# A change to a kernel

A Trainium2 kernel in raw Bass. Each change is traced through the code before it is run; then its result is given, and at the end why.

## The inputs

From the reference program:

~~~python
kernel_name = 'mk_decoder_preln_d1_seqx_r2_0d7545'
~~~

The reference program's inputs, by name, type and shape:

~~~text
x: float32 [16, 256, 512]
ctx_1024: float32 [16, 256, 512]
fside_BxSxS2_0: float32 [16, 256, 256]
L0_attn_Wr: float32 [1024, 512]
L0_attn_br: float32 [1024]
L0_attn_Wk: float32 [1024, 512]
L0_attn_bk: float32 [1024]
L0_attn_Wv: float32 [1024, 512]
L0_attn_bv: float32 [1024]
L0_attn_Wo: float32 [512, 1024]
L0_attn_bo: float32 [512]
L0_attn_time_decay: float32 [1024]
L0_attn_U: float32 [1024]
L0_xattn_Wq: float32 [512, 512]
L0_xattn_bq: float32 [512]
L0_xattn_Wk: float32 [512, 512]
L0_xattn_bk: float32 [512]
L0_xattn_Wv: float32 [512, 512]
L0_xattn_bv: float32 [512]
L0_xattn_Wo: float32 [512, 512]
L0_xattn_bo: float32 [512]
L0_ffn_W_r: float32 [512, 512]
L0_ffn_W_k: float32 [512, 512]
L0_ffn_W_v: float32 [512, 512]
L0_ffn_mu_r: float32 [512]
L0_ffn_mu_k: float32 [512]
~~~

## The kernel

This version passes the check below. Parts that the changes do not touch are left out, as marked.

~~~python
import math
from contextlib import ExitStack
import concourse.bass as bass
from concourse import mybir
F32 = mybir.dt.float32
F32R = mybir.dt.float32r
ALU = mybir.AluOpType
ACT = mybir.ActivationFunctionType
AX = mybir.AxisListType
P = 128
B, T, C = 16, 256, 512
BT = 2
# ... lines 13 to 15 left out
KC = C // P
H = 1024
HC = H // P
# ... lines 19 to 22 left out
SIG_CAP = 2.0 ** 60
# ... lines 24 to 26 left out
def wait(eng, sem, value):
    if not isinstance(value, int) or value > 0:
        eng.wait_ge(sem, value)
def over_tiles(eng, body, tail=1):
# ... lines 31 to 35 left out
def is_first(i):
    return isinstance(i, int) and i == 0
def is_last(i):
    return isinstance(i, int) and i == NT - 1
def tile_of(dram, i):
    if isinstance(i, int):
        return dram[i * BT:(i + 1) * BT].rearrange("b (h p) c -> p (b h) c", p=P)
    return dram[bass.ds(i * BT, BT)].rearrange("b (h p) c -> p (b h) c", p=P)
def three(pe, out, pairs, before=None):
# ... lines 45 to 52 left out
def fold(pe, sh, a, b, banks, chunks, before=None):
    for e in chunks:
# ... lines 55 to 57 left out
        for j in (1, 0, 3, 2):
            if e == 0 and before:
                before(j)
            cols = slice(j * P, (j + 1) * P)
# ... lines 62 to 66 left out
class Shared:
    def __init__(self, nc, ctx):
        def sb(name, shape):
            return ctx.enter_context(nc.sbuf_tensor(name, shape, F32))
        self.nc, self.slot_base = nc, -(-nc.sbuf_base // 32) * 32
        sb("slots", [P, 14, KC, C])
        self.fold_raw = {m: self.slot("b_raw_" + m, F32, 2 * j) for j, m in enumerate(("wq", "wk", "wv", "wo"))}
        self.ffn_raw = {m: self.slot("c_raw_" + m, F32, 2 * j) for j, m in enumerate("rkv")}
        self.ffn_lo = {m: self.slot(f"c_w{m}_lo", F32R, 2 * j) for j, m in enumerate("rkv")}
        self.ffn_hi = {m: self.slot(f"c_w{m}_hi", F32R, j) for m, j in (("r", 6), ("k", 10), ("v", 11))}
        self.xt = nc.alloc_sbuf_tensor_at("c_xt", [P, KC, BT, T + 1], F32, offset=self.slot_base + 8 * KC * C * 4)
        self.diff = self.slot("c_diff", F32, 1)
        self.mixed = {m: self.slot("c_mixed_" + m, F32, j) for m, j in (("r", 3), ("k", 5))}
        self.mr_hi, self.mr_lo = self.slot("c_mixed_r_hi", F32R, 12), self.slot("c_mixed_r_lo", F32R, 13)
# ... lines 81 to 85 left out
        self.id_sb = sb("ident_sb", [P, P])
        self.xin, self.xres = sb("xin", [P, SUB, C]), sb("xres", [P, SUB, C])
        self.bcol = sb("bcol", [P, 3, KC])
        self.out_row = sb("out_row", [P, C])
        self.mu_sb = sb("mu_sb", [P, 2, KC])
        self.stats, self.mv = sb("stats", [P, SUB, 6]), sb("mv", [P, SUB, 2])
        self.rstd, self.half, self.eps = sb("rstd", [P, SUB]), sb("half", [P, SUB]), sb("eps", [P, SUB])
        self.x1_stored, self.x2_stored = (ctx.enter_context(nc.semaphore(n)) for n in ("x1_stored", "x2_stored"))
        self.bank = [ctx.enter_context(nc.psum_tensor(f"bank{j}", [P, N], F32)) for j in range(8)]
        self.bias_folded = ctx.enter_context(nc.semaphore("bias_folded"))
        self.fold_hi = {m: self.slot(f"b_{m}_hi", F32R, j) for m, j in (("wq", 12), ("wk", 13), ("wv", 10), ("wo", 11))}
        self.fold_lo = {m: self.slot(f"b_{m}_lo", F32R, 2 * j) for j, m in enumerate(("wq", "wk", "wv", "wo"))}
        self.fold_high, self.wq_rest, self.wk_rest, self.fold_done, self.bias_left = (
            ctx.enter_context(nc.semaphore(n)) for n in ("fold_high", "wq_rest", "wk_rest", "fold_done", "bias_left"))
        self.qb = sb("qb", [P, KC])
        self.k_or_row = sb("k_or_row", [P, BT * (T + 2)])
        self.rk_row = self.k_or_row[:, 0:C]
        self.bqk = sb("bqk", [P, 1])
        self.bwide = self.slot("bwide", F32, 8)
# ... lines 105 to 108 left out
        self.x2_in = ctx.enter_context(nc.semaphore("x2_in"))
    def slot(self, name, dt, j, n=1):
        return self.nc.alloc_sbuf_tensor_at(name, [P, n * KC, C], dt,
                                             offset=self.slot_base + j * KC * C * 4)
def attention_pass(nc, sh, x, w_kvr, wo_t, cols, bo_b, trem, scanmask, ident, x1, cross):
    with ExitStack() as ctx:
        def sb(name, shape, dt=F32):
            return ctx.enter_context(nc.sbuf_tensor("a_" + name, shape, dt))
        def sem(name):
            return ctx.enter_context(nc.semaphore("a_" + name))
# ... lines 119 to 125 stand in the diff
        xt_lo = (sh.slot("a_xt_lo", F32R, 13), sb("xu_lo", [P, KC, N], F32R))
        bo_sb, trem_sb, mask_sb = sb("bo", [P, C]), sb("trem", [P, T]), sb("mask", [P, BT * (T + 1)])
        col = sb("col", [P, 5, HC])
        nbr, buk, negw = (sb(n, [P, HC]) for n in ("nbr", "buk", "negw"))
        shift, nmr = sb("shift", [P, 1]), sb("nmr", [P, SUB])
        eu, euv, yy = (sb(n, [P, BT, T]) for n in ("eu", "euv", "yy"))
        ee, ss, sv = (sb(n, [P, BT * (T + 1)]) for n in ("ee", "ss", "sv"))
        y_hi, y_lo = sb("y_hi", [P, 2, N], F32R), sb("y_lo", [P, 2, N], F32R)
        two = lambda a: a[:, :].rearrange("p (b t) -> p b t", b=BT)
        ee3, ss3, sv3 = two(ee), two(ss), two(sv)
        u3 = sh.k_or_row[:, 0:BT * (T + 1)].rearrange("p (b t) -> p b t", b=BT)
        flat = lambda a: a[:, :, :].rearrange("p b t -> p (b t)")
        ps = {m: sh.bank[j][:, :].rearrange("p (b t) -> p b t", b=BT) for j, m in enumerate(WM)}
        work, acc = sh.bank[3], sh.bank[4:]
        work3 = work[:, :].rearrange("p (b t) -> p b t", b=BT)
        def turn_bank(i, k):
# ... lines 142 to 148 stand in the diff
        mixed = {m: sem("mixed_" + m) for m in WM}
        edge_k, edge_v = sem("edge_k"), sem("edge_v")
        eu_exp, e_exp, r_exp, ln_done, rc_done, yhi_done, xhi_done, whi_done, normed = (
            sem(n) for n in ("eu_exp", "e_exp", "r_exp", "ln_done", "rc_done", "yhi_done", "xhi_done", "whi_done",
                             "normed"))
        arg_done, eu_clip, e_clip, ev_done, euv_done, s_scan, sv_scan, t_done, d_done, q_done, rd_done, y_done = (
            sem(n) for n in ("arg_done", "eu_clip", "e_clip", "ev_done", "euv_done", "s_scan", "sv_scan", "t_done",
                             "d_done", "q_done", "rd_done", "y_done"))
        xlo_done, st_done, mv_done, res_done, setup = (
            sem(n) for n in ("xlo_done", "st_done", "mv_done", "res_done", "setup"))
        bwide_done, dots_done = sem("bwide_done"), sem("dots_done")
        b_done, a_done, ylo_done, veps_done, nmean_done, rstd_made, rstd_done, bo_added, consts_set = (
# ... lines 161 to 174 stand in the diff
                body(i, 1)
                body(i + 1, 0)
            body(NT - 1, 1)
        block = ctx.enter_context(nc.Block())
        @block.sync
# ... lines 180 to 198 stand in the diff
                sp.wait_ge(res_done, i * SUB)
                sp.dma_start(tile_of(x1, i - 1), xres[:, :, :]).then_inc(stored, 16)
                sp.wait_ge(stored, i * 16)
                sp.dma_start(xres[:, :, :], tile_of(x, i)).then_inc(res_in, 16)
            for i in (NT - 1, NT):
                sp.wait_ge(res_done, i * SUB)
                sp.dma_start(tile_of(x1, i - 1), xres[:, :, :]).then_inc(stored, 16)
                if i < NT:
                    sp.wait_ge(stored, i * 16)
                    sp.dma_start(xres[:, :, :], tile_of(x, i)).then_inc(res_in, 16)
                    for m in WM:
                        sp.wait_ge(proj[m], i * HC + KC)
                    for m in ("wq", "wk", "wv", "wo"):
                        sp.dma_start(sh.fold_raw[m][:, :, :], cross[m]).then_inc(sh.fold_in, 16)
                    sp.wait_ge(turned, NT * KC)
                    sp.dma_start(xin[:, :, :], tile_of(x1, 0)).then_inc(sh.x1_in, 16)
# ... lines 215 to 217 left out
        def _(pe):
            te = nc.tensor
            def turn(i, k):
                wait(pe, normed, i * SUB + SUB)
                if not is_first(i):
                    wait(pe, xlo_done, i * KC + k)
                    wait(pe, y_done, (i - 1) * HC + 3 + k)
                for s in range(SUB):
                    last = te.transpose(turn_bank(i, k)[:, s * P:(s + 1) * P], xin[:, s, k * P:(k + 1) * P],
                                        id_sb[:, :])
                last.then_inc(turned, 1)
# ... lines 229 to 231 left out
            def project(m, i, par, c):
                g = i * HC + c
                def split(k):
                    wait(pe, xlo_done, i * KC + k + 1)
                if is_first(i):
                    pe.wait_ge(wlo_done[m], c + 1)
                wait(pe, {"k": arg_done, "v": ev_done, "r": d_done}[m], g)
                three(te, flat(ps[m]), [operands(m, par, c, k) for k in range(KC)],
                      split if c == 0 and m == "k" else None).then_inc(proj[m], 1)
            def output(i, c):
                g = i * HC + c
                if is_first(i):
                    pe.wait_ge(wlo_done["o"], c + 1)
# ... lines 245 to 263 left out
            raw = sh.fold_raw
            pe.wait_ge(consts_in, 16 * NCONST)
            for k in range(KC):
                turn(0, k)
            def body(i, par):
                for c in range(HC):
                    for m in WM:
# ... lines 271 to 273 left out
                    if is_last(i) and c == HC - 1:
# ... lines 275 to 277 left out
                        bias_product(sh.bank[0][:, :], lambda e: wide(2, e),
                                     lambda e: raw["wk"][:, e, :]).then_inc(sh.bias_folded, 1)
                    if c >= LAG:
                        output(i, c - LAG)
                    elif not is_first(i):
                        output(i - 1, HC + c - LAG)
            in_pairs(pe, body)
            pe.wait_ge(ev_done, LAST)
            bias_product(sh.bank[1][:, :], lambda e: wide(0, e),
                         lambda e: raw["wq"][:, e, :]).then_inc(sh.bias_folded, 1)
            output(NT - 1, HC - 2)
            pe.wait_ge(dots_done, 1 + KC)
            one = mask_sb[:, 1:2]
            te.matmul(sh.bank[0][:, 0:1], wide(3, 0), one, start=True, stop=True).then_inc(sh.bias_folded, 1)
            pe.wait_ge(d_done, LAST)
            bias_product(sh.bank[2][:, :], lambda e: wide(1, e),
                         lambda e: raw["wo"][:, e, :]).then_inc(sh.bias_folded, 1)
# ... lines 295 to 299 left out
            fold(te, sh, "wq", "wk", sh.bank, (0,), bank_left)
            output(NT - 1, HC - 1)
            fold(te, sh, "wq", "wk", sh.bank, range(1, KC)).then_inc(sh.fold_done, 1)
        @block.scalar
        def _(act):
# ... lines 305 to 312 stand in the diff
                              scale=rstd[:, s:s + 1]).then_inc(normed, 1)
            def xt_high(i, par, k):
                wait(act, turned, i * KC + k + 1)
                if not is_first(i):
                    wait(act, proj["r"], (i - 1) * HC)
                sc.activation(xt_hi[par][:, k, :], turn_bank(i, k)[:, :], ACT.Copy).then_inc(xhi_done, 1)
            def leave(m, g):
                if m == "k":
                    wait(act, mixed["r"], g)
                    wait(act, r_exp, 2 * g)
# ... lines 323 to 328 left out
                sc.activation(u3[:, :, 1:], ps[m][:, :, :], ACT.Copy, scale=MIX[m]).then_inc(left[m], 1)
            def edge(m, g, done):
                act.wait_ge(mixed[m], g + 1)
                sc.activation(ps[m][:, :, T - 1:T], u3[:, :, T - 1:T], ACT.Copy).then_inc(done, 1)
            def exp_u(g, c):
# ... lines 334 to 336 left out
                sc.activation(eu[:, :, :], ps["k"][:, :, :], ACT.Exp, bias=buk[:, c:c + 1]).then_inc(eu_exp, 1)
            def exp_e(g, c):
                act.wait_ge(arg_done, g + 1)
                sc.activation(ee3[:, :, 1:], ee3[:, :, 1:], ACT.Exp, bias=col[:, 1, c:c + 1]).then_inc(e_exp, 1)
            def exp_r(g, c):
                act.wait_ge(mixed["r"], g + 1)
                sc.activation(ps["r"][:, :, 0:T - 1], ps["r"][:, :, 0:T - 1], ACT.Exp, bias=nbr[:, c:c + 1],
# ... lines 344 to 349 stand in the diff
                wait(act, xlo_done, evicted)
                sc.activation(work3[:, :, :], ss3[:, :, 0:T], ACT.Ln, scale=2.0 ** -LN_SHIFT).then_inc(ln_done, 1)
            def first_reciprocal(g):
                act.wait_ge(ln_done, g + 1)
                sc.activation(work3[:, :, :], work3[:, :, :], ACT.Exp, scale=-1.0,
                              bias=shift[:, 0:1]).then_inc(rc_done, 1)
            def y_high(g, c):
                act.wait_ge(y_done, g + 1)
                wait(act, wo_done, g - 1)
                sc.activation(y_hi[:, c % 2, :], flat(yy), ACT.Copy).then_inc(yhi_done, 1)
            for s in range(SUB):
                normalise(0, s)
            for n in range(4):
# ... lines 363 to 368 stand in the diff
                for c in range(HC):
# ... lines 370 to 378 stand in the diff
                    edge("k", g, edge_k)
                    exp_u(g, c)
                    leave("v", g)
                    exp_e(g, c)
                    if back:
# ... lines 384 to 389 stand in the diff
                    exp_r(g, c)
                    k = c - 3
                    if 0 <= k < KC and ahead:
                        xt_high(i + 1, 1 - par, k)
                        log_d(g, (i + 1) * KC + k + 1)
                    else:
                        log_d(g, 0)
            def fold_split_high(e, a, b):
                for m in (a, b):
                    sc.activation(sh.fold_hi[m][:, e, :], sh.fold_raw[m][:, e, :], ACT.Copy).then_inc(sh.fold_high, 1)
# ... lines 400 to 404 left out
            y_high(LAST - 1, HC - 1)
            act.wait_ge(proj["r"], LAST)
            for e in range(KC):
                fold_split_high(e, "wv", "wo")
        @block.vector
        def _(dve):
# ... lines 411 to 417 stand in the diff
                ve.tensor_tensor(xt_lo[par][:, k, :], turn_bank(i, k)[:, :], xt_hi[par][:, k, :].bitcast(F32),
                                 ALU.subtract).then_inc(xlo_done, 1)
            def mix(m, g):
                dve.wait_ge(left[m], g + 1)
                ve.scalar_tensor_tensor(out=ps[m][:, :, 0:T - 1], in0=ps[m][:, :, 1:T], scalar=1.0 - MIX[m],
                                        in1=u3[:, :, 0:T - 1], op0=ALU.mult, op1=ALU.add).then_inc(mixed[m], 1)
            def decayed(g, c):
                dve.wait_ge(eu_exp, g + 1)
                ve.scalar_tensor_tensor(out=ee3[:, :, 1:],
                                        in0=trem_sb[:, :].unsqueeze(1).to_broadcast([P, BT, T]),
                                        scalar=negw[:, c:c + 1], in1=ps["k"][:, :, :],
                                        op0=ALU.mult, op1=ALU.add).then_inc(arg_done, 1)
            def clip(g):
                ve.tensor_scalar(eu[:, :, :], eu[:, :, :], CLIP_LO, CLIP_HI, ALU.max, ALU.min).then_inc(eu_clip, 1)
                dve.wait_ge(e_exp, g + 1)
                ve.tensor_scalar(ee3[:, :, 1:], ee3[:, :, 1:], CLIP_LO, CLIP_HI, ALU.max, ALU.min).then_inc(e_clip, 1)
# ... lines 434 to 458 stand in the diff
                ve.tensor_tensor(sv3[:, :, 0:T], work3[:, :, :], sv3[:, :, 0:T], ALU.mult).then_inc(q_done, 1)
                ve.tensor_tensor(work3[:, :, :], work3[:, :, :], ss3[:, :, 0:T], ALU.mult).then_inc(rd_done, 1)
            def refine(g):
                dve.wait_ge(rd_done, g + 1)
                dve.wait_ge(q_done, g + 1)
                wait(dve, ylo_done, g)
                ve.scalar_tensor_tensor(out=yy[:, :, :], in0=work3[:, :, :], scalar=2.0, in1=sv3[:, :, 0:T],
                                        op0=ALU.subtract, op1=ALU.mult).then_inc(y_done, 1)
            def statistics(i, s):
                if is_first(i):
                    dve.wait_ge(x0_in[s], 16)
                elif s == 0:
                    dve.wait_ge(x_in, i * 16)
                ve.bn_stats(stats[:, s, :], xin[:, s, :]).then_inc(st_done, 1)
# ... lines 473 to 475 left out
            def residual(i, subs):
                if 0 in subs:
                    wait(dve, wo_done, i * HC + HC)
                    wait(dve, bo_added, i + 1)
                for s in subs:
                    ve.tensor_tensor(xres[:, s, :], xres[:, s, :], acc[s][:, :], ALU.subtract).then_inc(res_done, 1)
# ... lines 482 to 484 left out
                statistics(0, s)
            dve.wait_ge(st_done, SUB)
            aggregate(0)
            dve.wait_ge(consts_in, 16 * NCONST)
# ... lines 489 to 496 stand in the diff
                dve.wait_ge(proj["v"], (NT - 1) * HC + KC)
                for j, b in enumerate((1, 2, 0)):
                    ve.tensor_copy(sh.bwide[:, j, :].rearrange("p (k r) -> p k r", k=KC),
                                   sh.bcol[:, b, :].unsqueeze(2).to_broadcast([P, KC, P])
                                   ).then_inc(bwide_done, 1)
                ve.tensor_tensor_reduce(out=sh.bwide[:, 3, C - KC:], in0=sh.bcol[:, 0, :],
                                        in1=sh.bcol[:, 1, :], scale=1.0, scalar=0.0, op0=ALU.mult,
                                        op1=ALU.add, accum_out=sh.bqk[:, 0:1]).then_inc(dots_done, 1)
                dve.wait_ge(dots_done, 1)
                ve.tensor_copy(sh.bwide[:, 3, 0:P], sh.bqk[:, 0:1].to_broadcast([P, P])
                               ).then_inc(bwide_done, 1)
            def body(i, par):
                for c in range(HC):
# ... lines 510 to 518 stand in the diff
                    if c == 1 and ahead:
                        aggregate(i + 1)
                    if back:
                        quotient(g - 1)
# ... lines 523 to 540 stand in the diff
                    if c == 1 and not is_first(i):
                        residual(i - 1, range(SUB))
                    if is_last(i) and c == HC - 2:
                        wide_biases()
            def fold_split_rest(m, e):
# ... lines 546 to 550 left out
            for c in range(KC):
                dve.wait_ge(dots_done, c + 1)
                ve.tensor_tensor_reduce(out=sh.bwide[:, 3, P:2 * P], in0=sh.bank[0][:, c * P:(c + 1) * P],
                                        in1=id_sb[:, :], scale=1.0, scalar=0.0, op0=ALU.mult, op1=ALU.add,
# ... lines 555 to 563 left out
            ve.tensor_tensor(sh.out_row[:, :], sh.out_row[:, :], sh.bank[2][:, :], ALU.add).then_inc(sh.bias_left, 1)
# ... lines 565 to 572 left out
        def _(pool):
            gp = nc.gpsimd
            def rstd_of(i):
                wait(pool, mv_done, i * SUB + SUB)
                wait(pool, normed, i * SUB)
                gp.tensor_tensor(rstd[:, :], mv[:, :, 1], eps[:, :], ALU.add).then_inc(veps_done, 1)
                gp.tensor_scalar(nmr[:, :], mv[:, :, 0], -1.0, None, ALU.mult).then_inc(nmean_done, 1)
                pool.wait_ge(veps_done, i + 1)
                gp.tensor_tensor(rstd[:, :], rstd[:, :], half[:, :], ALU.pow).then_inc(rstd_made, 1)
                pool.wait_ge(nmean_done, i + 1)
                pool.wait_ge(rstd_made, i + 1)
# ... lines 584 to 590 stand in the diff
                pool.wait_ge(s_scan, g + 1)
                gp.tensor_tensor(ss3[:, :, 0:T], ss3[:, :, 0:T], eu[:, :, :], ALU.add).then_inc(b_done, 1)
            def above(g):
                pool.wait_ge(euv_done, g + 1)
                pool.wait_ge(sv_scan, g + 1)
                gp.tensor_tensor(sv3[:, :, 0:T], sv3[:, :, 0:T], euv[:, :, :], ALU.add).then_inc(a_done, 1)
            def y_rest(g, c):
                pool.wait_ge(yhi_done, g + 1)
                gp.tensor_tensor(y_lo[:, c % 2, :], flat(yy), y_hi[:, c % 2, :].bitcast(F32),
                                 ALU.subtract).then_inc(ylo_done, 1)
            def add_bias(i, subs):
                if 0 in subs:
                    pool.wait_ge(res_in, i * 16 + 16)
                for s in subs:
                    last = gp.tensor_tensor(xres[:, s, :], xres[:, s, :], bo_sb[:, :], ALU.add)
                if SUB - 1 in subs:
                    last.then_inc(bo_added, 1)
            gp.memset(half[:, :], -0.5).then_inc(consts_set, 1)
            gp.memset(shift[:, :], -LN_SHIFT * math.log(2.0)).then_inc(consts_set, 1)
# ... lines 610 to 632 stand in the diff
                    add_bias(i, range(SUB))
            def fold_split_rest(m, e):
                pool.wait_ge(sh.fold_high, 2 * KC * (m == "wo") + 2 * e + 2)
                gp.tensor_tensor(sh.fold_lo[m][:, e, :], sh.fold_raw[m][:, e, :], sh.fold_hi[m][:, e, :].bitcast(F32),
                                 ALU.subtract).then_inc(sh.wk_rest, 1)
# ... lines 638 to 640 left out
            y_rest(LAST - 1, HC - 1)
# ... lines 642 to 644 left out
            for e in range(KC):
                fold_split_rest("wo", e)
def cross_pass(nc, sh, x1, ctx_in, ctx_t, fside, x2, ffn):
    with ExitStack() as ctx:
        def sb(name, shape, dt=F32):
            return ctx.enter_context(nc.sbuf_tensor("b_" + name, shape, dt))
        def sem(name):
            return ctx.enter_context(nc.semaphore("b_" + name))
        SCALE = 1.0 / math.sqrt(32.0)
        m_hi, m_lo, l_hi, l_lo, xt_hi, xt_lo = (
            sh.slot("b_" + n, F32R, j) for n, j in (("m_hi", 1), ("m_lo", 3), ("l_hi", 5), ("l_lo", 7),
                                                    ("xt_hi", 10), ("xt_lo", 11)))
        ct, cx = sh.slot("b_ct", F32, 8), sh.slot("b_cx", F32, 9)
        out_row, id_sb, xin, xres, stats, mv, rstd, half, eps = (
            sh.out_row, sh.id_sb, sh.xin, sh.xres, sh.stats, sh.mv, sh.rstd, sh.half, sh.eps)
        qb, rk_row, bqk = sh.qb, sh.rk_row, sh.bqk
        row_product = sb("row_product", [P, C])
        q_hi, q_lo = sh.slot("b_q_hi", F32R, 12), sh.slot("b_q_lo", F32R, 13)
        ct_hi, ct_lo = sb("ct_hi", [P, KC, N], F32R), sb("ct_lo", [P, KC, N], F32R)
        cx_hi, cx_lo = sb("cx_hi", [P, SUB, C], F32R), sb("cx_lo", [P, SUB, C], F32R)
        fs, pr = sb("fs", [P, SUB, T]), sb("pr", [P, SUB, T])
        pt_hi, pt_lo = sb("pt_hi", [P, BT, 2 * T], F32R), sb("pt_lo", [P, BT, 2 * T], F32R)
        pc_hi, pc_lo = sb("pc_hi", [P, KC, N], F32R), sb("pc_lo", [P, KC, N], F32R)
        rq_next, rq, mx, nb, rowsum, rinv = (sb(n, [P, SUB]) for n in ("rq_next", "rq", "mx", "nb", "rowsum",
                                                                      "rinv"))
        bank, acc = sh.bank[:4], sh.bank[4:]
        x_in, res_in, cx_in, ct_in, fs_in = (sem(n) for n in ("x_in", "res_in", "cx_in", "ct_in", "fs_in"))
        stored = sh.x2_stored
        fold_done, fold_left = sh.fold_done, sem("fold_left")
        turned, q_proj, sc_done, pt_done, pc_done, out_done = (
            sem(n) for n in ("turned", "q_proj", "sc_done", "pt_done", "pc_done", "out_done"))
        xhi_done, qhi_done, exp_done, pthi_done, pchi_done, cxhi_done, cthi_done, mlhi_done = (
            sem(n) for n in ("xhi_done", "qhi_done", "exp_done", "pthi_done", "pchi_done", "cxhi_done", "cthi_done",
                             "mlhi_done"))
        xlo_done, qlo_done, sc_left, mx_done, nb_done, rinv_done, ptlo_done, pclo_done, res_done = (
            sem(n) for n in ("xlo_done", "qlo_done", "sc_left", "mx_done", "nb_done", "rinv_done", "ptlo_done",
                             "pclo_done", "res_done"))
        st_done, mv_done, normed, rq_made, rq_moved = (
            sem(n) for n in ("st_done", "mv_done", "normed", "rq_made", "rq_moved"))
        veps_done, rstd_done, bo_added, cxlo_done, ctlo_done = (
            sem(n) for n in ("veps_done", "rstd_done", "bo_added", "cxlo_done", "ctlo_done"))
        fwhi_done = sem("fwhi_done")
# ... lines 687 to 701 left out
        def _(sp):
            sp.dma_start(ct[:, :, :], ct_view(0)).then_inc(ct_in, 16)
            sp.dma_start(fs[:, :, :], fs_view(0)).then_inc(fs_in, 16)
            sp.dma_start(cx[:, :, :], tile_of(ctx_in, 0)).then_inc(cx_in, 16)
            sp.wait_ge(sh.x1_stored, 16 * NT)
            sp.dma_start(xres[:, :, :], tile_of(x1, 0)).then_inc(res_in, 16)
            sp.wait_ge(turned, KC)
            sp.wait_ge(rq_made, SUB)
            sp.dma_start(xin[:, :, :], tile_of(x1, 1)).then_inc(x_in, 16)
            sp.wait_ge(turned, 2 * KC)
            sp.wait_ge(rq_made, 2 * SUB)
            sp.dma_start(xin[:, :, :], tile_of(x1, 2)).then_inc(x_in, 16)
# ... lines 714 to 719 left out
            def body(i):
                more = not is_last(i)
                if more:
                    sp.wait_ge(cxlo_done, (i + 1) * SUB)
                    sp.dma_start(cx[:, :, :], tile_of(ctx_in, i + 1)).then_inc(cx_in, 16)
                    sp.wait_ge(sc_left, i * SUB + SUB)
                    sp.dma_start(fs[:, :, :], fs_view(i + 1)).then_inc(fs_in, 16)
                if not isinstance(i, int) or i <= NT - 3:
# ... lines 728 to 730 left out
                    sp.wait_ge(turned, i * KC + 3 * KC)
                    if isinstance(i, int) and i == NT - 3:
                        sp.dma_start(xin[:, :, :], tile_of(x2, 0)).then_inc(sh.x2_in, 16)
                    else:
                        sp.dma_start(xin[:, :, :], tile_of(x1, i + 3)).then_inc(x_in, 16)
                if is_last(i):
                    sp.wait_ge(sh.ffn_turned, KC)
                    sp.dma_start(xin[:, :, :], tile_of(x2, 1)).then_inc(sh.x2_in, 16)
                sp.wait_ge(res_done, i * SUB + SUB)
                sp.dma_start(tile_of(x2, i), xres[:, :, :]).then_inc(stored, 16)
                if more:
                    sp.wait_ge(stored, i * 16 + 16)
                    sp.dma_start(xres[:, :, :], tile_of(x1, i + 1)).then_inc(res_in, 16)
            over_tiles(sp, body, 3)
        @block.tensor
        def _(pe):
# ... lines 747 to 749 left out
            def turn(i, k):
# ... lines 751 to 761 left out
                last.then_inc(turned, 1)
# ... lines 763 to 778 left out
            def query(i, c):
                early = isinstance(i, int) and i < 2
                def split(k):
# ... lines 782 to 790 left out
                three(te, bank[c % 2][:, :],
                      [((cut(m_hi, k, c), cut(m_lo, k, c)), (xt_hi[:, k, :], xt_lo[:, k, :]))
                       for k in range(KC)], split if c == 0 and early else None).then_inc(q_proj, 1)
            def scores(i, s):
                def split(k):
# ... lines 796 to 807 left out
                three(te, bank[s][:, 0:T],
                      [((cut(q_hi, k, s), cut(q_lo, k, s)), (ct_hi[:, k, keys], ct_lo[:, k, keys]))
                       for k in range(KC)], split if s == 0 and is_first(i) else None).then_inc(sc_done, 1)
# ... lines 811 to 853 left out
            fold(te, sh, "wv", "wo", acc, (KC - 1,)).then_inc(fold_done, 1)
# ... lines 855 to 890 left out
        def _(act):
            sc = nc.scalar
            def x_high(i, k):
                wait(act, turned, i * KC + k + 1)
                sc.activation(xt_hi[:, k, :], turn_bank(i, k)[:, :], ACT.Copy).then_inc(xhi_done, 1)
            def q_high(i, c):
                wait(act, q_proj, i * KC + c + 1)
                sc.activation(q_hi[:, c, :], bank[c % 2][:, :], ACT.Identity, bias=qb[:, c:c + 1]).then_inc(qhi_done, 1)
            def context_high(i, k):
                wait(act, ct_in, i * 16 + 16)
                wait(act, sc_done, i * SUB)
                sc.activation(ct_hi[:, k, :], ct[:, k, :], ACT.Copy).then_inc(cthi_done, 1)
            def context_high2(i, s):
                wait(act, cx_in, i * 16 + 16)
                wait(act, pc_done, i * KC)
                sc.activation(cx_hi[:, s, :], cx[:, s, :], ACT.Copy).then_inc(cxhi_done, 1)
            def ffn_high(m, k):
# ... lines 908 to 910 left out
                sc.activation(ffn_slots(m)[0][:, k, :], ffn_slots(m)[1][:, k, :], ACT.Copy).then_inc(fwhi_done, 1)
# ... lines 912 to 917 left out
            def probs_high(i, b):
                wait(act, pt_done, i * BT + b + 1)
                sc.activation(pt_hi[:, b, :], bank[2 + b][:, :], ACT.Copy).then_inc(pthi_done, 1)
            def pc_high(i, c):
                wait(act, pc_done, i * KC + c + 1)
                sc.activation(pc_hi[:, c, :], bank[c % 2][:, :], ACT.Copy).then_inc(pchi_done, 1)
            def leave_ffn(k):
# ... lines 925 to 927 left out
                sc.activation(sh.xt[:, k, :, 1:], bank[2 + k % 2][:, :].rearrange("p (b t) -> p b t", b=BT),
                              ACT.Copy).then_inc(sh.xt_left, 1)
            def mixed_high_ffn(k):
                act.wait_ge(sh.r_mixed, k + 1)
                act.wait_ge(sc_done, NT * SUB)
                sc.activation(sh.mr_hi[:, k, :], sh.mixed["r"][:, k, :], ACT.Copy).then_inc(sh.r_high, 1)
            def fold_high(n):
                act.wait_ge(fold_done, n // KC + 1)
                dst = (m_hi, l_hi)[n // KC][:, n % KC, :]
                sc.activation(dst, sh.bank[n][:, :], ACT.Copy).then_inc(mlhi_done, 1)
# ... lines 938 to 989 left out
        def _(dve):
            ve = nc.vector
            def rest(out, src, high, done):
                ve.tensor_tensor(out, src, high.bitcast(F32), ALU.subtract).then_inc(done, 1)
# ... lines 994 to 1001 left out
            def score(i, s):
# ... lines 1003 to 1008 left out
                ve.scalar_tensor_tensor(out=pr[:, s, :], in0=bank[s][:, 0:T], scalar=rq[:, s:s + 1],
                                        in1=fs[:, s, :], op0=ALU.add, op1=ALU.add).then_inc(sc_left, 1)
# ... lines 1011 to 1014 left out
                ve.tensor_scalar(nb[:, s:s + 1], mx[:, s:s + 1], -SCALE, None, ALU.mult).then_inc(nb_done, 1)
# ... lines 1016 to 1025 left out
            def residual(i):
# ... lines 1027 to 1029 left out
                for s in range(SUB):
                    ve.scalar_tensor_tensor(out=xres[:, s, :], in0=acc[s][:, :], scalar=rinv[:, s:s + 1],
                                            in1=xres[:, s, :], op0=ALU.mult, op1=ALU.add).then_inc(res_done, 1)
            def statistics(i, subs=range(SUB)):
# ... lines 1034 to 1039 left out
                else:
                    wait(dve, x_in, i * 16)
                for s in subs:
                    ve.bn_stats(stats[:, s, :], xin[:, s, :]).then_inc(st_done, 1)
# ... lines 1044 to 1046 left out
            def normalise(i):
                wait(dve, rstd_done, i + 1)
                for s in range(SUB):
                    ve.tensor_scalar(xin[:, s, :], xin[:, s, :], mv[:, s, 0:1], rstd[:, s:s + 1],
                                     ALU.subtract, ALU.mult).then_inc(normed, 1)
# ... lines 1052 to 1064 left out
            def mix_ffn(k):
# ... lines 1066 to 1073 left out
                ve.scalar_tensor_tensor(out=as_seqs(sh.mixed["r"][:, k, :]), in0=as_seqs(sh.diff[:, k, :]),
                                        scalar=sh.mu_sb[:, 0, k:k + 1], in1=sh.xt[:, k, :, 0:T],
                                        op0=ALU.mult, op1=ALU.add).then_inc(sh.r_mixed, 1)
# ... lines 1077 to 1152 left out
            for s in range(SUB):
                ve.bn_stats(stats[:, s, :], xin[:, s, :]).then_inc(sh.ffn_stats, 1)
        @block.gpsimd
        def _(pool):
            gp = nc.gpsimd
            def rstd_of(i):
                wait(pool, mv_done, i * SUB + SUB)
                wait(pool, normed, i * SUB)
                gp.tensor_tensor(rstd[:, :], mv[:, :, 1], eps[:, :], ALU.add).then_inc(veps_done, 1)
                wait(pool, veps_done, i + 1)
                gp.tensor_tensor(rstd[:, :], rstd[:, :], half[:, :], ALU.pow).then_inc(rstd_done, 1)
# ... lines 1164 to 1177 left out
            def add_bias(i):
                wait(pool, res_in, i * 16 + 16)
# ... lines 1180 to 1191 left out
            def body(i):
# ... lines 1193 to 1197 left out
                if not is_last(i):
                    for s in range(SUB):
                        context_rest2(i + 1, s)
                    if isinstance(i, int) and i == NT - TAIL:
# ... lines 1202 to 1206 left out
                        gp.memset(sh.xt[:, :, :, 0:1], 0.0).then_inc(sh.margin, 1)
            over_tiles(pool, body, TAIL)
def ffn_pass(nc, sh, x2, x3):
    with ExitStack() as ctx:
        def sb(name, shape, dt=F32):
            return ctx.enter_context(nc.sbuf_tensor("c_" + name, shape, dt))
        def sem(name):
            return ctx.enter_context(nc.semaphore("c_" + name))
        WM = "rkv"
        w_hi, w_lo = sh.ffn_hi, sh.ffn_lo
        mu_sb, id_sb, xin, xres, stats, mv, rstd, half, eps = (
# ... lines 1218 to 1226 left out
        x_in, res_in, stored = sh.x2_in, sem("res_in"), sem("stored")
        turned, r_proj, k_proj, v_done = sh.ffn_turned, sh.r_proj, sem("k_proj"), sem("v_done")
        xt_left = sh.xt_left
        e_exp, ln_done, rc_done, relu_done, square_done, khi_done, klo_done = (
            sem(n) for n in ("e_exp", "ln_done", "rc_done", "relu_done", "square_done", "khi_done", "klo_done"))
        diffed = sh.diffed
        mix_done = {"r": sh.r_mixed, "k": sem("mix_done_k")}
        mhi_done = {"r": sh.r_high, "k": sem("mhi_done_k")}
        mlo_done = {"r": sh.r_rest, "k": sem("mlo_done_k")}
        capped, rd_done, newton, gated, res_done, odd_res = (
            sem(n) for n in ("capped", "rd_done", "newton", "gated", "res_done", "odd_res"))
        st_done = sh.ffn_stats
        mv_done, normed, veps_done, rstd_done = (sem(n) for n in ("mv_done", "normed", "veps_done", "rstd_done"))
# ... lines 1240 to 1242 left out
        def _(sp):
            sp.wait_ge(sh.x2_stored, 16 * NT)
            sp.dma_start(xres[:, :, :], tile_of(x2, 0)).then_inc(res_in, 16)
            def body(i):
                if not isinstance(i, int) or i < NT - TAIL:
                    sp.wait_ge(turned, i * KC + 2 * KC)
                    sp.dma_start(xin[:, :, :], tile_of(x2, i + 2)).then_inc(x_in, 16)
                if is_last(i):
                    for s in range(SUB):
# ... lines 1252 to 1255 left out
                        sp.dma_start(tile_of(x3, i)[:, s:s + 1, :], xres[:, s:s + 1, :]).then_inc(stored, 16)
                    sp.wait_ge(stored, (NT - 1 + SUB) * 16)
                else:
                    sp.wait_ge(res_done, i * SUB + SUB)
                    sp.dma_start(tile_of(x3, i), xres[:, :, :]).then_inc(stored, 16)
                    sp.wait_ge(stored, i * 16 + 16)
                    sp.dma_start(xres[:, :, :], tile_of(x2, i + 1)).then_inc(res_in, 16)
            over_tiles(sp, body, TAIL)
        @block.tensor
        def _(pe):
# ... lines 1266 to 1268 left out
            def turn(i, k):
# ... lines 1270 to 1274 left out
                last.then_inc(turned, 1)
# ... lines 1276 to 1285 left out
            def key(i, c):
                def split(k):
# ... lines 1288 to 1292 left out
                three(te, bank[c % 2][:, :],
                      [((cut(w_hi["k"], k, c), cut(w_lo["k"], k, c)), (m_hi["k"][:, k, :], m_lo["k"][:, k, :]))
                       for k in range(KC)], split if c == 0 else None).then_inc(k_proj, 1)
# ... lines 1296 to 1323 left out
        def _(act):
            sc = nc.scalar
            def leave(i, k):
                wait(act, turned, i * KC + k + 1)
                for m in "rk":
                    wait(act, mix_done[m], (i - 1) * KC + k + 1)
                sc.activation(xt[:, k, :, 1:], seqs(bank[2 + k % 2][:, :]), ACT.Copy).then_inc(xt_left, 1)
            def mixed_high(m, i, k):
# ... lines 1332 to 1334 left out
                sc.activation(m_hi[m][:, k, :], mixed[m][:, k, :], ACT.Copy).then_inc(mhi_done[m], 1)
            def exp_r(i, s):
                wait(act, capped, i * SUB + s + 1)
                sc.activation(gate[:, s, :], gate[:, s, :], ACT.Exp, scale=-1.0).then_inc(e_exp, 1)
            def first_reciprocal(i, s):
                wait(act, e_exp, i * SUB + s + 1)
                wait(act, res_done, (i - 1) * SUB + s + 1)
                sc.activation(grec[:, s, :], gate[:, s, :], ACT.Ln, bias=1.0).then_inc(ln_done, 1)
                wait(act, ln_done, i * SUB + s + 1)
                sc.activation(grec[:, s, :], grec[:, s, :], ACT.Exp, scale=-1.0).then_inc(rc_done, 1)
            def relu_square(i, c):
# ... lines 1346 to 1348 left out
                sc.activation(ka[:, c % 2, :], bank[c % 2][:, :], ACT.Relu).then_inc(relu_done, 1)
                wait(act, relu_done, g + 1)
                sc.activation(ka[:, c % 2, :], ka[:, c % 2, :], ACT.Square).then_inc(square_done, 1)
# ... lines 1352 to 1354 left out
                sc.activation(k_hi[:, c, :], ka[:, c % 2, :], ACT.Copy).then_inc(khi_done, 1)
# ... lines 1356 to 1374 left out
        def _(dve):
# ... lines 1376 to 1388 left out
            def mix(m, i, k):
                wait(dve, diffed, i * KC + k + 1)
                wait(dve, mhi_done[m], (i - 1) * KC + k + 1)
                wait(dve, mlo_done[m], (i - 1) * KC + k + 1)
                ve.scalar_tensor_tensor(out=seqs(mixed[m][:, k, :]), in0=seqs(diff[:, k, :]),
                                        scalar=mu_sb[:, "rk".index(m), k:k + 1], in1=xt[:, k, :, 0:T],
                                        op0=ALU.mult, op1=ALU.add).then_inc(mix_done[m], 1)
# ... lines 1396 to 1460 left out
        def _(pool):
            gp = nc.gpsimd
# ... lines 1463 to 1477 left out
            def add(i, subs=range(SUB)):
# ... lines 1479 to 1501 left out
        sh = Shared(nc, ctx)
# ... lines 1503 to 1553 left out
~~~

## The check

Each version is built for the chip and then run in the instruction-level simulator with its race detector on. The run must end, and the outputs must be finite and agree with the reference within bounds. A version can fail by a data race, a semaphore race, a deadlock, NaN or inf, wrong values, a read of memory that it has not written, or a refusal by the build. The simulator fills memory that was never written with NaN and refuses most reads of bytes that still belong to an earlier tile. The race detector takes semaphore waits and drains, with what follows from them, as order. Queue order serves between TensorE's matmuls and transposes, except in the row-tile case below; on another engine it does not order a compute instruction's write after an earlier compute instruction's read, whatever the distance. It also counts as data races, when nothing orders them, two engines on one PSUM bank and 32-partition quadrant, reads included; two matmuls from different row tiles of one tiling mode into one bank and quadrant; and two Pool instructions in which different Q7 cores both read or both write the same 16 partitions, the cores being counted from each operand's start partition. A wait on an engine's compute instruction covers its earlier compute instructions. Most reads of SBUF or PSUM bytes last written under another tensor's name are refused, padding included.

## Change 1, to the kernel above

~~~diff
--- before.py
+++ after.py
@@ -119,7 +119,12 @@
         WM = "kvr"
         w_hi = {m: sh.slot(f"a_w{m}_hi", F32R, 2 * j, 2) for j, m in enumerate(WM)}
         w_lo = {m: sh.slot(f"a_w{m}_lo", F32R, 6 + 2 * j, 2) for j, m in enumerate(WM)}
-        wo_hi, wo_lo = sb("wo_hi", [P, HC, C], F32R), sb("wo_lo", [P, HC, C], F32R)
+        w_raw = {m: sh.slot(f"a_w{m}_raw", F32, 6 + 2 * j, 2) for j, m in enumerate(WM)}
+        wo_base = -(-nc.sbuf_base // 32) * 32
+        sb("wo", [P, 2, HC, C])
+        wo_hi = nc.alloc_sbuf_tensor_at("a_wo_hi", [P, HC, C], F32R, offset=wo_base)
+        wo_lo = nc.alloc_sbuf_tensor_at("a_wo_lo", [P, HC, C], F32R, offset=wo_base + HC * C * 4)
+        wo_raw = nc.alloc_sbuf_tensor_at("a_wo_raw", [P, HC, C], F32, offset=wo_base + HC * C * 4)
         xin, xres, id_sb, stats, mv, rstd, half, eps = (
             sh.xin, sh.xres, sh.id_sb, sh.stats, sh.mv, sh.rstd, sh.half, sh.eps)
         xt_hi = (sh.slot("a_xt_hi", F32R, 12), sb("xu_hi", [P, KC, N], F32R))
@@ -142,7 +147,7 @@
             return acc[k] if is_first(i) else work
         consts_in, x_in, res_in, stored = sem("consts_in"), sem("x_in"), sem("res_in"), sh.x1_stored
         x0_in = [sem(f"x0_in{s}") for s in range(SUB)]
-        stage_in = [sem(f"stage_in{j}") for j in range(4)]
+        chunks_in = [sem(f"chunks_in{j}") for j in range(4)]
         proj = {m: sem("proj_" + m) for m in WM}
         wo_done, turned = sem("wo_done"), sem("turned")
         left = {m: sem("left_" + m) for m in WM}
@@ -161,14 +166,22 @@
             sem(n) for n in ("b_done", "a_done", "ylo_done", "veps_done", "nmean_done", "rstd_made", "rstd_done",
                              "bo_added", "consts_set"))
         wlo_done = {m: sem("wlo_done_" + m) for m in "kvro"}
-        NCONST = 5
-        STAGED = 4 * HC
+        NCONST = 4
+        AHEAD = 2
         LAST = NT * HC
         def piece(n):
             c, m = divmod(n, 4)
             if m == 3:
                 return wo_t[c], wo_hi[:, c, :], wo_lo[:, c, :]
             return w_kvr[WM[m]][c], w_hi[WM[m]][:, c, :], w_lo[WM[m]][:, c, :]
+        def raw(n):
+            c, m = divmod(n, 4)
+            return (wo_raw if m == 3 else w_raw[WM[m]])[:, c, :]
+        def group(c):
+            return c if c < 2 else 2 if c < 4 else 3
+        def wait_piece(eng, n):
+            j = group(n // 4)
+            eng.wait_ge(chunks_in[j], 64 * (1, 1, 2, 4)[j])
         def in_pairs(eng, body):
             body(0, 0)
             with eng.Fori(1, NT - 1, 2) as i:
@@ -180,19 +193,15 @@
         def _(sp):
             for s in range(SUB):
                 sp.dma_start(xin[:, s:s + 1, :], tile_of(x, 0)[:, s:s + 1, :]).then_inc(x0_in[s], 16)
-            for dst, src in ((col[:, :, :], cols), (trem_sb[:, :], trem), (mask_sb[:, :], scanmask),
-                             (id_sb[:, :], ident), (bo_sb[:, :], bo_b)):
+            for dst, src in ((id_sb[:, :], ident), (col[:, :, :], cols), (trem_sb[:, :], trem),
+                             (mask_sb[:, :], scanmask)):
                 sp.dma_start(dst, src).then_inc(consts_in, 16)
-            for n in range(STAGED):
-                if n >= 4:
-                    sp.wait_ge(wlo_done["kvro"[n % 4]], n // 4)
-                sp.dma_start(xres[:, n % 4, :], piece(n)[0]).then_inc(stage_in[n % 4], 16)
-                if n == 7:
-                    sp.wait_ge(turned, KC)
-                    sp.dma_start(xin[:, :, :], tile_of(x, 1)).then_inc(x_in, 16)
-            for m in "kvro":
-                sp.wait_ge(wlo_done[m], HC)
+            for n in range(4 * HC):
+                sp.dma_start(raw(n), piece(n)[0]).then_inc(chunks_in[group(n // 4)], 16)
+            sp.dma_start(bo_sb[:, :], bo_b).then_inc(res_in, 16)
             sp.dma_start(xres[:, :, :], tile_of(x, 0)).then_inc(res_in, 16)
+            sp.wait_ge(turned, KC)
+            sp.dma_start(xin[:, :, :], tile_of(x, 1)).then_inc(x_in, 16)
             with sp.Fori(1, NT - 1) as i:
                 sp.wait_ge(turned, i * KC + KC)
                 sp.dma_start(xin[:, :, :], tile_of(x, i + 1)).then_inc(x_in, 16)
@@ -305,8 +314,8 @@
             sc = nc.scalar
             sc.preload_act_table_set(TABLES)
             def split_high(n):
-                act.wait_ge(stage_in[n % 4], 16 * (n // 4 + 1))
-                sc.activation(piece(n)[1], xres[:, n % 4, :], ACT.Copy).then_inc(whi_done, 1)
+                wait_piece(act, n)
+                sc.activation(piece(n)[1], raw(n), ACT.Copy).then_inc(whi_done, 1)
             def normalise(i, s):
                 act.wait_ge(rstd_done, i + 1)
                 sc.activation(xin[:, s, :], xin[:, s, :], ACT.Identity, bias=nmr[:, s:s + 1],
@@ -344,6 +353,8 @@
                               scale=-1.0).then_inc(r_exp, 1)
                 sc.activation(ps["r"][:, :, T - 1:T], u3[:, :, T - 1:T], ACT.Exp, bias=nbr[:, c:c + 1],
                               scale=-1.0).then_inc(r_exp, 1)
+                act.wait_ge(r_exp, 2 * g + 2)
+                sc.activation(ps["r"][:, :, :], ps["r"][:, :, :], ACT.Identity, bias=1.0).then_inc(t_done, 1)
             def log_d(g, evicted):
                 act.wait_ge(d_done, g + 1)
                 wait(act, y_done, g)
@@ -363,6 +374,8 @@
                 split_high(n)
             for k in range(KC):
                 xt_high(0, 0, k)
+            for n in range(4, 4 * AHEAD):
+                split_high(n)
             act.wait_ge(setup, 4)
             act.wait_ge(consts_set, 3)
             def body(i, par):
@@ -370,9 +383,6 @@
                     g = i * HC + c
                     back = c > 0 or not is_first(i)
                     ahead = not is_last(i)
-                    if is_first(i) and c < HC - 1:
-                        for m in range(4):
-                            split_high(4 * (c + 1) + m)
                     leave("k", g)
                     if back:
                         first_reciprocal(g - 1)
@@ -384,6 +394,9 @@
                         y_high(g - 1, (c - 1) % HC)
                     edge("v", g, edge_v)
                     leave("r", g)
+                    if is_first(i) and c < HC - AHEAD:
+                        for m in range(4):
+                            split_high(4 * (c + AHEAD) + m)
                     if 1 <= c < 3 and ahead:
                         normalise(i + 1, 2 * c - 2)
                         normalise(i + 1, 2 * c - 1)
@@ -411,7 +424,7 @@
             ve = nc.vector
             def split_rest(n):
                 dve.wait_ge(whi_done, n + 1)
-                ve.tensor_tensor(piece(n)[2], xres[:, n % 4, :], piece(n)[1].bitcast(F32),
+                ve.tensor_tensor(piece(n)[2], raw(n), piece(n)[1].bitcast(F32),
                                  ALU.subtract).then_inc(wlo_done["kvro"[n % 4]], 1)
             def xt_rest(i, par, k):
                 wait(dve, xhi_done, i * KC + k + 1)
@@ -434,25 +447,23 @@
             def scan_e(g):
                 dve.wait_ge(e_clip, g + 1)
                 ve.tensor_tensor_scan(ss[:, :], mask_sb[:, :], ee[:, :], 0.0, ALU.mult, ALU.add).then_inc(s_scan, 1)
-            def weigh(g, c):
+            def weigh_own(g, c):
                 dve.wait_ge(edge_v, g + 1)
                 wait(dve, a_done, g)
                 ve.scalar_tensor_tensor(out=euv[:, :, :], in0=ps["v"][:, :, :], scalar=col[:, 2, c:c + 1],
                                         in1=eu[:, :, :], op0=ALU.add, op1=ALU.mult).then_inc(euv_done, 1)
+            def weigh(g, c):
                 dve.wait_ge(s_scan, g + 1)
                 ve.scalar_tensor_tensor(out=ee3[:, :, 1:], in0=ps["v"][:, :, :], scalar=col[:, 2, c:c + 1],
                                         in1=ee3[:, :, 1:], op0=ALU.add, op1=ALU.mult).then_inc(ev_done, 1)
             def scan_ev(g):
                 dve.wait_ge(ev_done, g + 1)
                 ve.tensor_tensor_scan(sv[:, :], mask_sb[:, :], ee[:, :], 0.0, ALU.mult, ALU.add).then_inc(sv_scan, 1)
-            def one_plus(g):
-                dve.wait_ge(r_exp, 2 * g + 2)
-                ve.tensor_scalar(ps["r"][:, :, :], ps["r"][:, :, :], SIG_CAP, 1.0, ALU.min,
-                                 ALU.add).then_inc(t_done, 1)
             def denominator(g):
                 dve.wait_ge(t_done, g + 1)
                 dve.wait_ge(b_done, g + 1)
-                ve.tensor_tensor(ss3[:, :, 0:T], ps["r"][:, :, :], ss3[:, :, 0:T], ALU.mult).then_inc(d_done, 1)
+                ve.scalar_tensor_tensor(out=ss3[:, :, 0:T], in0=ps["r"][:, :, :], scalar=SIG_CAP,
+                                        in1=ss3[:, :, 0:T], op0=ALU.min, op1=ALU.mult).then_inc(d_done, 1)
             def quotient(g):
                 dve.wait_ge(rc_done, g + 1)
                 dve.wait_ge(a_done, g + 1)
@@ -489,8 +500,10 @@
             ve.tensor_scalar(nbr[:, :], col[:, 0, :], -1.0, None, ALU.mult).then_inc(setup, 1)
             ve.tensor_tensor(buk[:, :], col[:, 1, :], col[:, 4, :], ALU.add).then_inc(setup, 1)
             ve.tensor_scalar(negw[:, :], col[:, 3, :], 0.0, -1.0, ALU.max, ALU.mult).then_inc(setup, 1)
+            split_rest(0)
             for k in range(KC):
                 xt_rest(0, 0, k)
+            split_rest(4)
             dve.wait_ge(setup, 4)
             def wide_biases():
                 dve.wait_ge(sh.bias_in, 32)
@@ -510,9 +523,6 @@
                     g = i * HC + c
                     back = c > 0 or not is_first(i)
                     ahead = not is_last(i)
-                    split = is_first(i) and c < HC - 1
-                    if split:
-                        split_rest(4 * (c + 1))
                     if c == 1 and ahead:
                         dve.wait_ge(st_done, (i + 1) * SUB + SUB)
                     mix("k", g)
@@ -523,18 +533,18 @@
                     decayed(g, c)
                     if back:
                         refine(g - 1)
-                    if split:
-                        split_rest(4 * (c + 1) + 3)
                     mix("v", g)
                     clip(g)
                     scan_e(g)
+                    weigh_own(g, c)
+                    mix("r", g)
                     weigh(g, c)
-                    mix("r", g)
                     scan_ev(g)
-                    one_plus(g)
                     if 3 <= c < 3 + KC and ahead:
                         xt_rest(i + 1, 1 - par, c - 3)
                     denominator(g)
+                    if is_first(i) and c < HC - AHEAD:
+                        split_rest(4 * (c + AHEAD))
                     if c == 0 and ahead:
                         for s in range(SUB):
                             statistics(i + 1, s)
@@ -584,7 +594,7 @@
                 gp.tensor_tensor(nmr[:, :], nmr[:, :], rstd[:, :], ALU.mult).then_inc(rstd_done, 1)
             def split_rest(n):
                 pool.wait_ge(whi_done, n + 1)
-                gp.tensor_tensor(piece(n)[2], xres[:, n % 4, :], piece(n)[1].bitcast(F32),
+                gp.tensor_tensor(piece(n)[2], raw(n), piece(n)[1].bitcast(F32),
                                  ALU.subtract).then_inc(wlo_done["kvro"[n % 4]], 1)
             def below(g):
                 pool.wait_ge(eu_clip, g + 1)
@@ -610,23 +620,21 @@
             gp.memset(eps[:, :], LN_EPS).then_inc(consts_set, 1)
             pool.wait_ge(consts_set, 3)
             rstd_of(0)
-            for n in range(4):
-                split_rest(n)
-            pool.wait_ge(consts_in, 16 * NCONST)
+            for n in range(1, 4 * AHEAD):
+                if n % 4:
+                    split_rest(n)
             def body(i, par):
                 for c in range(HC):
                     g = i * HC + c
-                    split = is_first(i) and c < HC - 1
-                    if split:
-                        split_rest(4 * (c + 1) + 1)
                     if c == 1 and not is_last(i):
                         rstd_of(i + 1)
                     below(g)
                     above(g)
                     if c > 0 or not is_first(i):
                         y_rest(g - 1, (c - 1) % HC)
-                    if split:
-                        split_rest(4 * (c + 1) + 2)
+                    if is_first(i) and c < HC - AHEAD:
+                        for m in range(1, 4):
+                            split_rest(4 * (c + AHEAD) + m)
                     if c >= HC - SUB and not is_first(i):
                         add_bias(i, (c - HC + SUB,))
                 if is_first(i):
~~~

### Trace

1. The hunks in order.
 - 119: adds `w_raw` over the `w_lo` slots 6 to 11; `wo_hi`, `wo_lo`, `wo_raw` are placed in one `sb("wo", ...)` area, raw over lo.
 - 142: four `chunks_in` semaphores replace `stage_in`.
 - 161: `NCONST` 5 to 4, `AHEAD = 2`; helpers `raw`, `group`, `wait_piece`.
 - 180: SP loads ident first, then all 32 weight pieces straight to `raw(n)`, then `bo_sb` and `xres`, both on `res_in`, then `xin`.
 - 305, 344, 363, 370, 384 (ACT): `split_high` reads `raw(n)`; a new Identity on `ps["r"]` gives `t_done`; splits move two chunks ahead.
 - 411, 434, 489, 510, 523 (DVE): `split_rest` reads raw; `weigh` is split into `weigh_own` and `weigh`; `one_plus` is gone and `denominator` takes the cap; splits are reordered.
 - 584, 610 (Pool): `split_rest` reads raw; Pool takes m = 1, 2, 3; the `consts_in` wait is dropped.

2. Placement. Old `wo_hi` plus `wo_lo` took 2 × 8 × 512 × 4 = 32768 bytes per partition; the new `sb("wo", [P, 2, HC, C])` takes the same. `wo_base` is `nc.sbuf_base` rounded up to 32, the form `slot_base` uses. Lo and raw both start at `wo_base + 16384` and end at 32768. `w_raw` repeats the offsets of `w_lo`, ending before slot 12 of `a_xt_hi`. No growth that matters.

3. Do names and bytes agree? DMA writes `raw(n)`; ACT reads it by that name and writes hi; `split_rest` reads raw and hi and writes lo on the same bytes, element by element. PE then reads lo, last written as lo. ACT's read of raw precedes the overwrite through `dve.wait_ge(whi_done, n + 1)` and the matching Pool wait. The DMA is ordered before `split_rest` through ACT's wait and `whi_done`. Nothing reads raw after lo is written.

4. `chunks_in`. Group 0 is c = 0: 4 DMAs, wait 64. Group 1 is c = 1: 64. Group 2 is c = 2, 3: 8 DMAs, 128. Group 3 is c = 4 to 7: 16 DMAs, 256. Each wait needs the full total, so sharing the semaphore is harmless. `consts_in` gets 4 × 16 = 64 and is waited at `16 * NCONST` = 64. Both close.

5. Prologue progress. Pool does `rstd_of(0)` before its splits; ACT normalises, splits 0 to 3, runs `xt_high`, then splits 4 to 7. PE turns after `consts_in` and `normed`. DVE `split_rest(0)` needs `whi_done` 1, then `xt_rest`, then `split_rest(4)` needs 5. Pool waits up to 8. `wlo_done["k"]` comes only from DVE, the other three only from Pool. Every wait has an earlier producer.

6. Body progress, trip c = 0 of tile 0. ACT splits pieces 8 to 11 after `leave("r", g)`; DVE `split_rest(8)` follows `denominator`; Pool 9 to 11 follow `above`. PE at c = 2 waits `wlo_done[m]` 3, which these supply. At c = 5 the last split is 28 to 31; c = 6 and 7 add none. Does the new DVE order block? `weigh_own` waits `edge_v`, which ACT gives after `mix("v")`; `mix("r")` waits ACT's `leave("r")`, issued after that edge; `denominator` waits `t_done`, after `exp_r`, which needs `mixed["r"]`. No cycle.

7. PSUM and arithmetic of the moved work. The Identity on `ps["r"]` follows `act.wait_ge(r_exp, 2 * g + 2)`; DVE's `denominator` reads the bank only after `t_done`, and PE rewrites it after `wait(pe, {"k": arg_done, "v": ev_done, "r": d_done}[m], g)`. `weigh` reads `ps["v"]` after DVE already waited `edge_v` in `weigh_own`, and `ev_done` comes after both reads. `denominator` has one PSUM input and one SBUF input, within the Trainium skill's PSUM page limit of one PSUM tensor input for VectorE. min(1 + e, 2^60) against min(e, 2^60) + 1 agrees within rounding.

8. `bo_sb` and `res_in`. Pool lost `pool.wait_ge(consts_in, 16 * NCONST)`, so `bo_sb` must be covered elsewhere. SP now issues `sp.dma_start(bo_sb[:, :], bo_b).then_inc(res_in, 16)` and, with no wait between, `sp.dma_start(xres[:, :, :], tile_of(x, 0)).then_inc(res_in, 16)`. The consumer is `add_bias`, lines between hunks 584 and 610, both shifted by 10, so it is unchanged: `pool.wait_ge(res_in, i * 16 + 16)`. For i = 0 it waits 16, while `bo_sb` and `xres` together give 32. Is 16 enough?

9. It is not. Either DMA, or part of each, can bring `res_in` to 16. The Trainium skill's DMA page states that two DMAs in flight on one semaphore can let a wait pass before the earlier has landed, and that one queue does not order their completion. Does another wait order the `xres` load before Pool's add? Pool's other waits in tile 0 are `whi_done`, `eu_clip`, `s_scan`, `euv_done`, `sv_scan`, `yhi_done` and rstd counts; none stems from the `xres` DMA. SP's own next wait is `turned`, no `res_in` wait. Nothing closes it.

10. Later trips repeat it one behind. `add_bias(1)` waits 32, which `bo` and tile 0 already supply; tile 1's `xres` load brings 48. That load follows `res_done` from `residual(0)` and its store, and Pool adds at c = 4 of tile 1 with no order against it. In tile 15 the wait is 256 and the total 272. So `xres` is touched unordered in every tile, and the values may be stale too.

11. Which form comes first? The first affected instruction is Pool's wait for 16 at the end of tile 0, which two unordered increments can meet on every schedule. The add that follows, reading and writing `xres` against the DMA write, is a data race, but one instruction later. Stale values would show later still.

12. Weighing: overlay, chunk counts, reordering and the ACT-side `t_done` hold. The `res_in` count is short by 16 because the bias load joined that semaphore while its wait stayed. The expected failure is a semaphore race at `add_bias(0)`, with a data race on `xres` as the nearest alternative report.

Verdict before the run: it fails with a semaphore race (chance of passing: 4 in 100).

### Result

The version failed with a data race.

~~~text
RaceCondition: Single-core race (core 0)
READ(xres) without proper synchronization with prior op WRITE(xres) that updates a_res_in to 48, but this READ only waited on a_res_in >= 32. The prior op is SDMA packets on HWDGE queue of SP (qSPDynamicHW) engines 0,1,2,3,4,5,6,7,8,9,10,11,12,13,14,15 (#45 on engine 0).
Prior Instruction I-176 :  SP DMACopy out=[dt.float32@xres_set:[[2048, 128], [512, 4], [1, 512]], R64[SP_bcreg0_lo:SP_bcreg0_hi]] in=[dt.float32@in_x_set:R[SP_tmp_174][[512, 128], [65536, 4], [1, 512]], R64[SP_bcreg0_lo:SP_bcreg0_hi]] queue=qSPDynamicHW mode=Copy oob_is_err=True cce_op=AluOpType.bypass single_packet=False ant_dge_precooked=True  update:S[a_res_in]+=16
Current Instruction I-5041 :  PL TensorTensor wait:S[a_res_in]>=R[Pool_tmp_5038] out=[dt.float32@xres_set:[[2048, 128], [1, 512]]] in=[dt.float32@xres_set:[[2048, 128], [1, 512]], dt.float32@a_bo_set:[[512, 128], [1, 512]]] op=AluOpType.add 
~~~

## Trying a fix

Steps 8 to 10 found this. The message is step 10's tile 1: Pool's `xres` add waited `a_res_in` >= 32, while the load brings 48. `bo_b` on `res_in` set it off; the wait must count it, so each tile needs `i * 16 + 32`.

~~~diff
--- before.py
+++ after.py
@@ -611,5 +611,5 @@
             def add_bias(i, subs):
                 if 0 in subs:
-                    pool.wait_ge(res_in, i * 16 + 16)
+                    pool.wait_ge(res_in, i * 16 + 32)
                 for s in subs:
                     last = gp.tensor_tensor(xres[:, s, :], xres[:, s, :], bo_sb[:, :], ALU.add)
~~~

Tile 0 now waits 32, the full total of the bias and `xres` loads. Tile 15 waits 272, also the full total, so no deadlock arises. The next `xres` load follows `residual`, which waits `bo_added`, hence it is ordered after Pool's wait. No space is added. The run stopped in tile 1, so a later fault in the steady loop or the fold tail could still be hidden, but the order of the moved work looks closed. Chance of passing: 90 in 100.

The patched version passed the check.

The run confirms that counting the bias load in `add_bias` cures the fault; it was not run on a chip. The wait is exact in each tile, so no order beyond the change's own loads is added, and nothing of the change is given up. The forecast's "Tile 15 waits 272" is false: `B` = 16 and `BT` = 2 give eight tiles, and tile 7 waits for 144 of 144.

## Why change 1 failed

For a DMA issued by SP, as here, a wait must reach the count of the DMA whose bytes a compute instruction uses, unless another wait already orders that DMA. Before the change only `xres` loads raised `res_in`, and `consts_in` covered `bo_sb`. A chip is exposed too: the Trainium skill's DMA page says that data is known to have landed only at the full increment. Pool could add the bias to old bytes that the load then overwrites.

The trace in hindsight. Steps 8 and 10 hold on the short count and the wait that runs one load behind, but step 9's "Nothing closes it" is wrong for tile 0. SP issues the `xin` load of tile 1 after that of `xres`; DVE waits for `x_in` in `statistics(1, s)`, and Pool waits for `mv_done` in `rstd_of(1)` at c = 1, before its add. Both loads cover 128 partitions and so run on all 16 DMA engines. On each engine the increment of the `xin` load lands only after the engine's earlier writes, those of `xres` and `bo_sb` among them. The full count of `x_in` therefore orders both before Pool's add in tile 0, and the run reported nothing there.

In tile 1 the `xres` load follows the `xin` load of tile 2, so that chain does not cover it. Step 10's "unordered in every tile" and step 11's "on every schedule" at tile 0 are therefore false, and the choice of a semaphore race fell with them: the message names a data race in a later tile.

Step 10's tile 15 is also wrong: `B` = 16 and `BT` = 2 give eight tiles, so the last wait of the failing version is 128 against 144.

To carry over. When a DMA is moved onto a semaphore that already counts another stream, recount every wait on it for the first and a later trip. Before naming the trip that fails, follow the waits on later DMAs of the same queue: the full count of one also covers an earlier DMA if it runs on every DMA engine that the earlier one used.
